# A change to a kernel

A Trainium2 kernel in raw Bass. Each change is traced through the code before it is run; then its result is given, and at the end why.

## The inputs

The reference program's inputs, by name, type and shape:

~~~text
x: float32 [6250, 256]
src: int32 [100000]
dst: int32 [100000]
edge_weight1: float32 [100000, 1]
L0_gnn_mW1: float32 [513, 256]
L0_gnn_mb1: float32 [256]
L0_gnn_ln_g: float32 [256]
L0_gnn_ln_b: float32 [256]
L0_gnn_mW2: float32 [256, 256]
L0_gnn_mb2: float32 [256]
L0_gnn_uW1: float32 [512, 256]
L0_gnn_ub1: float32 [256]
L0_gnn_uW2: float32 [256, 256]
L0_gnn_ub2: float32 [256]
L0_ffn_router_w: float32 [8, 256]
L0_ffn_w1: float32 [8, 256, 256]
L0_ffn_b1: float32 [8, 256]
L0_ffn_w2: float32 [8, 256, 256]
L0_ffn_b2: float32 [8, 256]
~~~

## The kernel

This version passes the check below. Parts that the changes do not touch are left out, as marked.

~~~python
from contextlib import ExitStack
import numpy as np
import concourse.bass as bass
from concourse import mybir
from concourse.alu_op_type import AluOpType as ALU
f32, bf16, i32 = mybir.dt.float32, mybir.dt.bfloat16, mybir.dt.int32
i16 = mybir.dt.int16
ACT = mybir.ActivationFunctionType
AX = mybir.AxisListType
P = 128
N, D, E, X = 6250, 256, 100000, 8
KC = D // P
NB = 125
BK = N // NB
EC = E // NB
CQ = 4
CF = 2 * CQ
GC = 50
NG = EC // GC
SB = 10
NS = GC // SB
# ... lines 22 to 26 left out
G = ((E + NG * BK * (CQ - 1)) // CQ + BK * (CT - 1)) // CT
PAIRS = -(-G // 2)
TB = 4
TAILS = -(-PAIRS // TB)
TR = 2 * TB
TP = TAILS
# ... lines 33 to 52 left out
NP2 = BK // 2
K2 = 2
XT = 2 * -(-(K2 * N + X * (P - 1)) // (2 * P))
XW = D + 1
XD = 8
assert XT + 16 <= P
class Step:
    def __init__(self, it, unroll, c):
        self.it, self.unroll, self.c = it, unroll, c
    def __sub__(self, lag):
        return Step(self.it, self.unroll, self.c - lag)
    def __add__(self, lead):
        return Step(self.it, self.unroll, self.c + lead)
    def of(self, scale=1, add=0):
        const = scale * self.c + add
        return const if isinstance(self.it, int) else self.it * (scale * self.unroll) + const
    def per(self, d, scale=1, add=0):
        const = scale * (self.c // d) + add
        return const if isinstance(self.it, int) else self.it * (scale * self.unroll // d) + const
    def mod(self, k):
        return self.c % k
    def within(self, n):
        return not isinstance(self.it, int) or 0 <= self.c < n
def pipeline(eng, n, depth, unroll, step, enter=None, peel=1):
    first = max(peel, -(-depth // unroll))
    last = (n - 1) // unroll
    assert last > first
    for b in range(first):
        if enter:
            enter(b)
        for c in range(unroll):
            step(Step(0, unroll, b * unroll + c))
    with eng.Fori(0, last - first) as it:
        if enter:
            enter(it + first)
        for c in range(unroll):
            step(Step(it, unroll, first * unroll + c))
    for m in range(last * unroll, n + depth):
        if enter and m % unroll == 0:
            enter(m // unroll)
        step(Step(0, unroll, m))
def wait(eng, sem, value):
    if isinstance(value, int) and value <= 0:
        return
    eng.wait_ge(sem, value)
# ... lines 98 to 101 left out
def gnn_moe_kernel(nc, x, src, dst, edge_w, mW1, mb1, ln_g, ln_b, mW2, mb2, uW1, ub1, uW2, ub2,
                   router_w, w1, b1, w2, b2, out):
    ctx = ExitStack()
    with ctx:
        def sb(name, shape, dt=f32):
            return ctx.enter_context(nc.sbuf_tensor(name, shape, dt))
        def sem(name):
            return ctx.enter_context(nc.semaphore(name))
        ctx.enter_context(nc.allow_non_contiguous_dma(reason="small vectors laid along partitions"))
# ... lines 111 to 117 stand in the diff
        srcd = nc.dram_tensor("tile_sources", (1, G * P), bf16).ap()
        wtd = nc.dram_tensor("tile_weights", (3, G * P), bf16).ap()
        tabd = nc.dram_tensor("tile_blocks", (2, P, TABP), i32).ap()
        ablk = sb("ablk", [P, BK, 3, D], bf16)
        agg = sb("agg", [P, BK, D])
        rec = sb("rec", [P, G, 2])
# ... lines 124 to 128 left out
        ident = sb("ident", [P, P])
# ... lines 130 to 134 left out
        ps = ctx.enter_context(nc.psum_tensor("ps", [P, 8, 512], f32))
# ... lines 136 to 144 left out
        e = slice(0, NB)
# ... lines 146 to 155 left out
        nch, lc, before, delta, step_of, lcp, fresh = [chunks() for _ in range(7)]
# ... lines 157 to 171 left out
        onesh = cut(P // 2, dt=bf16)
# ... lines 173 to 183 left out
        W1ab = cut(KC * 2 * D, "p (k n) -> p k n", k=KC)
        mb1b = cut(D)
        atmp = mb1b
        lng = cut(KC)
        lnb = cut(KC)
        late = at[0]
        w1c = cut(D)
        wcp = cut(3 * D // 2, "p (k n) -> p k n", dt=bf16, k=3)
        uout = work[:, late:late + KC * 2 * NB].rearrange("p (k u n) -> p k u n", k=KC, u=2)
        mbp = cut(D // 2, dt=bf16)
        uW1h = cut(KC * D, "p (k n) -> p k n", k=KC)
# ... lines 195 to 208 left out
        prods = prod.rearrange("p r c b -> p (r c b)")
# ... lines 210 to 252 left out
        sorted_ps = sem("columns_sorted")
        staged = sem("chunks_staged")
# ... lines 255 to 262 left out
        cols_tr = sem("columns_turned")
        rel_copied = sem("rel_copied")
# ... lines 265 to 276 left out
        hn_tr = sem("hn_tr")
        hnT_ready = sem("hnT_ready")
        ab_ready = sem("ab_ready")
        b_copied = sem("ab_copied")
        c2_ready = sem("second_part")
        c3_ready = sem("third_part")
        a_taken = sem("a_taken")
        b_stored = sem("b_stored")
        u_in = sem("u_in")
        u_ps = sem("u_ps")
# ... lines 287 to 292 stand in the diff
                sp.dma_start(srci[e], src.rearrange("(p c) -> p c", p=NB)).then_inc(src_in, 16)
                sp.dma_start(dsti[e], dst.rearrange("(p c) -> p c", p=NB)).then_inc(edges_in, 16)
                sp.dma_start(dwt[e], edge_w.rearrange("(p c) o -> p (c o)", p=NB)).then_inc(edges_in, 16)
                sp.wait_ge(zeros_set, 1)
                zeros = rec[0:TP, :, :].rearrange("p g f -> p (g f)")[:, 0:CT * CF * TR // 2]
                for k in range(2):
                    for p in TPARTS:
                        sp.dma_start(recd[k * (CH // 2):(k + 1) * (CH // 2), :].rearrange("(t r) f -> t (r f)", t=TP)[p],
                                     zeros[p]).then_inc(zeros_out, 16)
                xv = x.rearrange("(t p) f -> p t f", p=NB)
                for t in range(0, BK, 10):
                    for p in PARTS:
                        sp.dma_start(agg[p, t:t + 10, :], xv[p, t:t + 10, :]).then_inc(x_in, 16)
                for h in range(2):
                    sp.dma_start(W1ab[:, :, h * D:(h + 1) * D],
# ... lines 308 to 314 left out
                sp.dma_start(uW1h, uW1[0:D, :].rearrange("(k p) n -> p k n", p=P)).then_inc(u_in, 16)
# ... lines 316 to 320 left out
                sp.dma_start(ablk[NB:P, :, :, :].rearrange("p b k n -> p b (k n)"), row).then_inc(wcol_in, 16)
                sp.wait_ge(blk_ready, 2)
                sp.dma_start(tabd.rearrange("h p k -> p h k"), tblki).then_inc(blk_out, 16)
                def stores(t):
                    sp.wait_ge(b_copied, 2 * (t + 1))
                    for p in PARTS:
                        sp.dma_start(dstd[t * NB + p.start:t * NB + p.stop, :], agg[p, t, :]).then_inc(b_stored, 16)
# ... lines 328 to 340 stand in the diff
                sp.wait_ge(pads_set, 2)
                tabline = tabd.rearrange("h p k -> h (p k)")
                sp.dma_start(tabrow[:, PADT:PADT + P * TABP], tabline[0:1]).then_inc(blk_in, 16)
                sp.dma_start(tabdve[:, PADD:PADD + P * TABP], tabline[1:2]).then_inc(blk_in, 16)
                for k in range(4):
                    sp.wait_ge(rows_ready, k + 1)
# ... lines 347 to 352 stand in the diff
                sp.wait_ge(blk_in, 32)
                sp.wait_ge(rows_out, 128)
            @block.gpsimd
            def _(pool):
                nc.gpsimd.memset(rec[:, :, :], 0.0).then_inc(zeros_set, 1)
                nc.gpsimd.iota(iota_f[:, :], pattern=[[1, P]], base=0, channel_multiplier=0,
                               allow_small_or_imprecise_dtypes=True).then_inc(consts, 1)
                nc.gpsimd.memset(onesf, 1.0).then_inc(consts, 1)
                nc.gpsimd.memset(ident[:, :], 0.0).then_inc(consts, 1)
                nc.gpsimd.memset(onesh, 1.0).then_inc(consts, 1)
# ... lines 363 to 365 left out
                nc.gpsimd.iota(pidn[:, :], pattern=[[1, 1]], base=0, channel_multiplier=1,
                               allow_small_or_imprecise_dtypes=True).then_inc(consts, 1)
                nc.gpsimd.iota(gidx, pattern=[[1, TABP]], base=0, channel_multiplier=TABP,
                               allow_small_or_imprecise_dtypes=True).then_inc(consts, 1)
                nc.gpsimd.iota(jj, pattern=[[0, NG], [P, KQ]], base=0, channel_multiplier=1,
                               allow_small_or_imprecise_dtypes=True).then_inc(consts, 1)
                nc.gpsimd.iota(spare, pattern=[[SPARE, NG]], base=CH, channel_multiplier=0,
                               allow_small_or_imprecise_dtypes=True).then_inc(consts, 1)
                pool.wait_ge(consts, 11)
                nc.gpsimd.affine_select(out=ident[:, :], in_=ident[:, :], compare_op=ALU.not_equal, fill=1.0,
                                        base=0, pattern=[[-1, P]], channel_multiplier=1).then_inc(consts, 1)
                nc.gpsimd.affine_select(out=tri, in_=onesf, compare_op=ALU.is_gt, fill=0.0,
                                        base=0, pattern=[[1, P]], channel_multiplier=-1).then_inc(consts, 1)
# ... lines 379 to 385 left out
                o, h = slice(0, 1), slice(0, 65)
                after(nc.gpsimd.tensor_copy(wcp[o, 0], w1c[o]))
                after(nc.gpsimd.tensor_tensor(w1c[o], w1c[o], wcp[o, 0], ALU.subtract))
                after(nc.gpsimd.tensor_copy(wcp[o, 1], w1c[o]))
                after(nc.gpsimd.tensor_tensor(w1c[o], w1c[o], wcp[o, 1], ALU.subtract))
                nc.gpsimd.tensor_copy(wcp[o, 2], w1c[o]).then_inc(wcol_ready, 1)
                after(nc.gpsimd.memset(mbp[h], 0.0))
                for k in range(3):
                    row = slice(32 * k, 32 * k + 1)
                    after(nc.gpsimd.tensor_copy(part[h], mb1b[h]))
                    nc.gpsimd.tensor_copy(mbp[row], part[row]).then_inc(bias_ready, 1)
                    pool.wait_ge(bias_ready, k + 1)
                    if k < 2:
                        after(nc.gpsimd.tensor_tensor(mb1b[h], mb1b[h], part[h], ALU.subtract))
                pool.wait_ge(home_ready, 1)
                pool.wait_ge(zeros_out, 64)
                for g in range(NG):
# ... lines 403 to 408 stand in the diff
                for i in range(RG):
                    pool.wait_ge(scat[i], 16 * KQ * (NG // RG))
                for p in TPARTS:
                    nc.gpsimd.dma_start(recl[p], recd[0:CH, :].rearrange("(t r) f -> t (r f)", t=TP)[p]).then_inc(recl_in, 16)
# ... lines 413 to 416 left out
            def _(dve):
# ... lines 418 to 432 left out
                link(v.tensor_scalar(blkf[e], blkf[e], RND, None, ALU.subtract))
                dve.wait_ge(consts, 14)
                for g in range(NG - 1):
                    block_one_hots(g)
                dve.wait_ge(zeros_out, 64)
                block_one_hots(NG - 1)
# ... lines 439 to 466 left out
                v.tensor_tensor(tt[64:65], lc[64:65, :, 0:BK], step_of[64:65, :, 0:BK], ALU.subtract).then_inc(lc_ready, 1)
# ... lines 468 to 499 left out
                def positions(g):
                    dve.wait_ge(rank_ps, g + 1)
                    for s in range(NS + 1):
                        if s < NS:
# ... lines 504 to 506 left out
                        if s > 0:
                            dve.wait_ge(rank_taken, g * NS + s)
                            link(v.tensor_reduce(out=pos[e, (s - 1) * SB:s * SB], in_=prod[e, (s - 1) % 2], axis=AX.X, op=ALU.add))
# ... lines 510 to 517 left out
                def operands(g, s):
                    m = g * NS + s
                    r = m % RI
                    wait(dve, sorted_ps, m - RI + 1)
                    wait(dve, lov_ready, m - 1)
                    wait(dve, w_ready, m - 1)
                    cols = slice(s * SB, (s + 1) * SB)
# ... lines 525 to 530 left out
                    v.tensor_tensor(lov[e, r, :, 0, :], lo1[e, m % 2],
                                    val[e, g * GC + s * SB:g * GC + (s + 1) * SB, 0:1].to_broadcast([NB, SB, LO]),
                                    ALU.mult).then_inc(lov_ready, 1)
# ... lines 534 to 540 stand in the diff
                def node_parts(m):
                    if m % 2 == 1 and m >= 3:
                        second((m - 3) // 2)
                    if m % 2 == 0 and m >= 4:
                        third((m - 4) // 2)
# ... lines 546 to 556 left out
                for g in range(NG):
                    for s in range(NS - 2):
                        operands(g, s)
                        node_parts(g * NS + s)
                    if g + 1 < NG:
                        positions(g + 1)
                    operands(g, NS - 2)
                    node_parts(g * NS + NS - 2)
                    if g + 1 < NG:
                        split_a()
                    operands(g, NS - 1)
                    node_parts(g * NS + NS - 1)
                    if g + 1 < NG:
                        dve.wait_ge(lov_ready, (g + 1) * NS)
                        split_b()
                for t in range(BK - LATE - 1, BK - 5):
                    third(t - 1)
                    second(t)
# ... lines 575 to 578 left out
                    v.tensor_scalar(lnbb[:, k], onesf, lnb[:, k:k + 1], None, ALU.mult).then_inc(w2g_ready, 1)
                dve.wait_ge(w2m_ready, 1)
                for k in range(KC):
# ... lines 582 to 591 stand in the diff
                link(v.tensor_scalar(relt.bitcast(i32), packi, 13, None, ALU.arith_shift_right))
                link(v.tensor_scalar(packi, packi, (1 << 13) - 1, None, ALU.bitwise_and))
                link(v.tensor_copy(dstt, packi))
# ... lines 595 to 599 left out
                link(v.tensor_tensor(wres, pairs[:, :, 1], rowf[:, 1], ALU.subtract))
                link(v.tensor_copy(rowf[:, 2], wres))
                dve.sem_inc(rows_ready, 1)
                link(v.tensor_tensor(wres, wres, rowf[:, 2], ALU.subtract))
                v.tensor_copy(rowf[:, 3], wres).then_inc(rows_ready, 1)
                dve.wait_ge(cols_tr, 2)
# ... lines 606 to 611 stand in the diff
                    act.wait_ge(tt_ps, NG // 2 * (h + 1))
                    nc.scalar.activation(tt[0:NC, NG // 2 * h:NG // 2 * (h + 1), :],
                                         ps[0:NC, 6 + h, 0:NG // 2 * BK].rearrange("p (g b) -> p g b", b=BK),
                                         ACT.Copy).then_inc(tt_ready, 1)
                def mean(t):
                    nc.scalar.activation(ps[e, 7, 0:D], agg[e, t, :], ACT.Copy, scale=-1.0 / D,
                                         accum_out=negm[e, t:t + 1]).then_inc(stat_mean, 1)
                def spread(t):
                    act.wait_ge(stat_mean, t + 1)
                    wait(act, stat_sq, t)
                    nc.scalar.activation(ps[e, 7, D:2 * D], agg[e, t, :], ACT.Square, bias=negm[e, t:t + 1],
                                         accum_out=sqs[e, t:t + 1]).then_inc(stat_sq, 1)
                def normal(t):
                    nc.scalar.activation(agg[e, t, :], agg[e, t, :], ACT.Identity, bias=sqs[e, t:t + 1],
# ... lines 626 to 643 stand in the diff
                def weights(m):
                    wait(act, sorted_ps, m - RI + 1)
                    act.wait_ge(lo_ready, m + 1)
                    for c in range(SB):
                        last = nc.scalar.activation(lov[e, m % RI, c, 1, :], lo1[e, m % 2, c, :], ACT.Copy,
# ... lines 649 to 664 left out
                normal(0)
                weights(0)
                for m in range(NG * NS):
                    if m + 1 < NG * NS:
                        weights(m + 1)
                    if m % NS == NS - 1:
                        g = m // NS
                        act.wait_ge(sorted_ps, m + 1)
                        wait(act, scat[g % RG], 16 * KQ * (g // RG))
                        nc.scalar.activation(stage[:, g % RG, :].rearrange("p (n f) -> p f n", f=2),
                                             ps[:, 5, 0:2 * LO].rearrange("p (f n) -> p f n", f=2), ACT.Copy).then_inc(staged, 1)
                    t = m // 2
                    if m % 2 == 0:
                        turned(t)
                        if t > 0:
                            second(t - 1)
                    else:
# ... lines 682 to 699 stand in the diff
                def position_sums(g):
                    wait(pe, rank_taken, g * NS)
                    for s in range(NS):
                        for j in range(s * NS, s * NS + NS):
                            t_.matmul(ps[:, s, (j - s * NS) * CB * BK:(j + 1 - s * NS) * CB * BK],
                                      ahead[0:65, j:j + 1].to_broadcast([65, P]),
                                      tt[0:65, g, :].unsqueeze(1).to_broadcast([65, CB, BK]), start=(j == s * NS), stop=False)
                    for s in range(NS):
                        cols = ps[:, s, 0:SB * BK].rearrange("p (c r b) -> p c r b", r=CB, b=BK)
                        t_.matmul(cols[:, :, 1, :], onesh[e, :],
                                  one_hot(g)[e, s * SB:(s + 1) * SB, :].rearrange("p (c r) b -> p c r b", r=CB)[:, :, 0, :],
                                  start=False, stop=False)
                    for s in range(NS):
                        last = t_.matmul(ps[:, s, 0:SB * BK], trib[e, :],
# ... lines 714 to 717 left out
                for g in range(NG):
                    pe.wait_ge(oh_ready, g + 1)
                    h, at_g = g // (NG // 2), g % (NG // 2) * BK
                    for c in range(GC):
                        w = NC - 1 - c // CB
                        last = t_.matmul(ps[0:NC, 6 + h, at_g:at_g + BK], pick[e, w:w + NC], one_hot(g)[e, c, :],
                                         start=(c == 0), stop=(c == GC - 1))
                    last.then_inc(tt_ps, 1)
                for h in range(2):
                    pe.wait_ge(tt_ready, h + 1)
                    t_.matmul(ps[:, h, 0:NG // 2 * BK], onesh[0:NC, :],
                              tt[0:NC, NG // 2 * h:NG // 2 * (h + 1), :].rearrange("p g b -> p (g b)"),
# ... lines 730 to 752 stand in the diff
                pe.wait_ge(u_in, 16)
                pe.wait_ge(w_in, 16 * 8)
                pe.wait_ge(bias_ready, 3)
                for g in range(NG):
                    if g + 1 < NG:
                        position_sums(g + 1)
                    wait(pe, staged, g)
                    for s in range(NS):
                        m = g * NS + s
# ... lines 762 to 764 left out
                        for c in range(SB):
                            last = t_.matmul(ps[:, 5, 0:2 * LO], hi1[e, r, c, :],
                                             lov[e, r, c].rearrange("p f n -> p (f n)"),
                                             start=(s + c == 0), stop=(s * SB + c == GC - 1))
                        last.then_inc(sorted_ps, 1)
                        if m % 2 == 0:
# ... lines 771 to 778 stand in the diff
                    nc.tensor.matmul(ps[:, 0, 0:D], onesf, W2g[:, k], start=(k == 0), stop=(k == KC - 1))
                for k in range(KC):
# ... lines 781 to 788 stand in the diff
                    for k in range(TR):
# ... lines 790 to 795 stand in the diff
        NB8 = 4
        NEWTON = 3
# ... lines 798 to 800 left out
        sa = cut(RS * 2 * D, "p (r u n) -> p r u n", r=RS, u=2)
# ... lines 802 to 813 left out
        def messages():
            n_pairs, n_tails = PAIRS, TAILS
            own = []
            def sem(name):
                own.append(nc.alloc_semaphore(name=name))
                return own[-1]
# ... lines 820 to 834 left out
            with nc.Block() as block:
# ... lines 836 to 845 left out
                def _(pool):
                    def gather(m):
# ... lines 848 to 851 left out
                        for u in range(2):
                            c = (r * 2 + u)
                            pool.indirect_dma_start(bg[:, r, u, :], None, dstd,
                                                    bass.IndirectOffsetOnAxis(ap=stage_i[:, c:c + 1], axis=0)).then_inc(gath[r], 16)
# ... lines 856 to 860 left out
                def _(dve):
                    v = nc.vector
                    def stage_idx(m, pairs):
                        c = 2 * m.mod(RB)
                        n = min(2 * pairs, 2 * (n_pairs - m.c)) if isinstance(m.it, int) else 2 * pairs
                        v.tensor_copy(stage_i[:, c:c + n], rec[:, bass.ds(m.of(2), n), 1].bitcast(i32)).then_inc(idx_st, 1)
# ... lines 867 to 918 left out
                    def step(m):
# ... lines 920 to 924 left out
                        if isinstance(m.it, int) and m.c < AC:
                            v.memset(agg[:, m.c * (BK // AC):(m.c + 1) * (BK // AC), :], 0.0).then_inc(agg_clear, 1)
# ... lines 927 to 963 left out
                def _(act):
                    def step(m):
                        wait(act, pe_steps, m.of(1, 0))
                        a = m - LC
                        if a.within(n_pairs):
                            nc.scalar.activation(sT[:, a.mod(RT)].rearrange("p u k n -> p (u k n)"), ps[:, 3 + a.mod(2), :],
                                                 ACT.Copy).then_inc(sT_ready, 1)
# ... lines 971 to 992 left out
                def _(pe):
                    t_ = nc.tensor
# ... lines 995 to 1122 left out
        n_ = slice(0, NB)
        UA, U1, U2, UT, UL = 1, 2, 4, 5, 6
        def update(eng, step):
            pipeline(eng, NP2, UL, RH, step, peel=2)
        with nc.Block() as block:
            @block.sync
            def _(sp):
                sp.dma_start(uW1s, uW1[D:2 * D, :].rearrange("(k p) n -> p k n", p=P)).then_inc(uw_in, 16)
                sp.dma_start(uW2s, uW2.rearrange("(k p) n -> p k n", p=P)).then_inc(uw_in, 16)
# ... lines 1132 to 1138 stand in the diff
                def step(m):
                    a = m - UA
                    if a.within(NP2):
                        wait(sp, y1b_ready, a.of(1, -1))
                        sp.dma_start(un[a.mod(2)], ud[bass.ds(a.of(), 1)].rearrange("t p k u n -> (t p) k (u n)")).then_inc(un_in[a.mod(2)], 16)
                    s = m.mod(RP)
                    if m.within(NP2):
                        wait(sp, xh_ready, m.of(1, 1 - RP))
                        rows = x[bass.ds(m.of(2 * NB), 2 * NB), :].rearrange("(u p) f -> p u f", p=NB)
# ... lines 1148 to 1150 left out
                pipeline(sp, NP2, UA, RP, step, peel=2)
                for g in range(NP2 * XD // 2, XT, XD // 2):
                    d, o = min(XD // 2, XT - g), g % XD
                    sp.dma_start(xsv[:, g:g + d, :], padrow[:, o:o + d]).then_inc(xpads_out, 16)
# ... lines 1155 to 1160 left out
                sp.wait_ge(xpads_out, 16 * -(-XT // (XD // 2)))
            @block.gpsimd
            def _(pool):
                nc.gpsimd.memset(padrow, 0.0).then_inc(padrow_set, 1)
                pool.wait_ge(padrow_set, 1)
                nc.gpsimd.iota(padrow[:, :, D].bitcast(i32), pattern=[[P, XD]], base=K2 * N,
                               channel_multiplier=1).then_inc(padrow_set, 1)
                nc.gpsimd.memset(half3, -0.5).then_inc(half3_ready, 1)
                pool.wait_ge(half3_ready, 1)
                def step(m):
                    a = m - U2
                    if a.within(NP2):
                        pool.wait_ge(var3_ready, a.of(1, 1))
                        nc.gpsimd.tensor_tensor(mv3[n_, bass.ds(a.of(2), 2), 1], var3[a.mod(2)][n_], half3[n_], ALU.pow).then_inc(rstd3_ready, 1)
                update(pool, step)
            @block.vector
            def _(dve):
# ... lines 1178 to 1182 left out
                def step(m):
# ... lines 1184 to 1191 left out
                    if a.within(NP2):
# ... lines 1193 to 1202 left out
                        for u in range(2):
                            t = bass.ds(a.of(2, u), 1)
                            v.bn_stats(raw3[n_, u], agg[n_, t, :].rearrange("p t f -> p (t f)")).then_inc(raw3_ready, 1)
# ... lines 1206 to 1228 left out
            def _(act):
                act.wait_ge(uw_in, 64)
                act.wait_ge(rw_tr, 1)
                nc.scalar.activation(rws, ps[:, 7, 0:KC * X].rearrange("p (k e) -> p k e", k=KC), ACT.Copy).then_inc(rwT_ready, 1)
                def step(m):
                    if m.within(NP2):
                        wait_apart(act, agg_tr, m.of(1, -1), passed_act)
                        nc.scalar.activation(aggcp[m.mod(2)][n_], agg[n_, bass.ds(m.of(2), 2), :], ACT.Copy).then_inc(aggcp_ready, 1)
                    a = m - UA
                    if a.within(NP2):
                        act.wait_ge(agg_tr, a.of(1, 1))
                        wait(act, y1_ps, a.of(1, -1))
                        nc.scalar.activation(aggT[a.mod(2)], ps[:, a.mod(2), 0:4 * NB].rearrange("p (k n) -> p k n", k=KC),
                                             ACT.Copy).then_inc(aggT_ready, 1)
# ... lines 1243 to 1259 left out
                    if a.within(NP2):
                        wait_apart(act, lg_ps, a.of(1, 1), passed_act)
                        nc.scalar.activation(lg[n_, bass.ds(a.of(2), 2), :],
                                             ps[n_, 5, 0:2 * X].rearrange("p (u e) -> p u e", u=2), ACT.Copy).then_inc(lg_ready, 1)
                    a = m - UT
                    if a.within(NP2):
                        act.wait_ge(tb_tr, a.of(1, 1))
                        wait(act, lg_ps, a.of(1, -1))
                        nc.scalar.activation(tT[a.mod(2)], ps[:, 3, 0:4 * NB].rearrange("p (k n) -> p k n", k=KC),
                                             ACT.Copy).then_inc(tT_ready, 1)
                update(act, step)
            @block.tensor
            def _(pe):
                t_ = nc.tensor
# ... lines 1274 to 1350 left out
        with nc.Block() as block:
            @block.gpsimd
            def _(pool):
# ... lines 1354 to 1357 left out
                nc.gpsimd.iota(home, pattern=[[K2 * NB, BK], [1, K2]], base=0, channel_multiplier=K2).then_inc(iox_ready, 1)
# ... lines 1359 to 1361 left out
                nc.gpsimd.affine_select(out=tri2, in_=ones2, compare_op=ALU.is_gt, fill=0.0,
                                        base=0, pattern=[[1, P]], channel_multiplier=-1).then_inc(iox_ready, 1)
# ... lines 1364 to 1372 left out
            def _(dve):
# ... lines 1374 to 1384 left out
                v.tensor_tensor(lg[n_], lg[n_], wide(m1), ALU.subtract).then_inc(sh_ready, 1)
# ... lines 1386 to 1423 left out
                link(v.tensor_tensor(slot[n_].rearrange("p e k t -> p e (k t)"), slot[n_].rearrange("p e k t -> p e (k t)"),
                                     xbase[n_].unsqueeze(2).to_broadcast([NB, X, K2 * BK]), ALU.add))
                link(v.tensor_tensor(slotf, slotf, takf, ALU.mult))
                link(v.tensor_reduce(out=xposf[n_].rearrange("p k t -> p (k t)"),
                                     in_=slot[n_].rearrange("p e k t -> p (k t) e"), axis=AX.X, op=ALU.add))
# ... lines 1429 to 1434 left out
            def _(pe):
                t_ = nc.tensor
                pe.wait_ge(xcnt_ready, 1)
                t_.matmul(ps[:, 4, 0:X], tri2[n_, :], xcnt[n_], start=True, stop=True).then_inc(xpre_ready, 1)
                t_.matmul(ps[:, 5, 0:X], ones2[n_], xcnt[n_], start=True, stop=True).then_inc(xpre_ready, 1)
        XP = XT // 2
        RX, RY, RS = 8, 4, 4
        L1, L2H, L2 = 1, 2, 3
        cut(0, restart=True)
        ts = cut(RS * K2 * XW, "p (r k w) -> p r k w", r=RS, k=K2)
        tslot = cut(RS * K2, "p (r k) -> p r k", dt=i32, r=RS)
        xs = cut(RX * 2 * XW, "p (r u w) -> p r u w", r=RX, u=2)
# ... lines 1447 to 1450 left out
        hT = cut(2 * 2 * D, "p (r n) -> p r n", r=2)
        tsr = ts.bitcast(i32)
        xsr = xs.bitcast(i32)
        w1f = w1s.rearrange("p k e n -> p k (e n)")
# ... lines 1455 to 1460 stand in the diff
        xs_tr = sem("xs_tr")
        xsT_ready = sem("xsT_ready")
# ... lines 1463 to 1470 left out
        with nc.Block() as block:
            @block.sync
            def _(sp):
                for r in range(RS):
                    sp.wait_ge(ts_out[r], 16 * K2 * len(range(r, BK, RS)))
                def step(m):
                    r = m.mod(RX)
                    wait(sp, y_out[m.mod(RY)], m.per(RY, 32, -32))
                    sp.dma_start(xs[:, r], xsd[bass.ds(m.of(2 * P), 2 * P), :].rearrange("(u p) w -> p u w", p=P)).then_inc(xs_in[r], 16)
# ... lines 1480 to 1491 stand in the diff
                    if y.within(XP):
                        r = y.mod(RY)
                        wait_apart(pool, yb_ready, y.of(1, 1), passed_pool)
                        for u in range(2):
                            pool.indirect_dma_start(yd, bass.IndirectOffsetOnAxis(ap=xsr[:, y.mod(RX), u, D:XW], axis=0),
                                                    yb[:, r, u], None).then_inc(y_out[r], 16)
                pipeline(pool, XP, L2, RX, step)
# ... lines 1499 to 1501 left out
            def _(dve):
                v = nc.vector
                def route(m):
                    r = m.mod(RS)
                    wait(dve, ts_out[r], m.per(RS, 16 * K2, 0))
                    wait(dve, xt_added, m.of(1, 1 - RS))
                    t = bass.ds(m.of(), 1)
                    v.tensor_scalar(ts[n_, r, :, 0:D], agg[n_, t, :].to_broadcast([NB, K2, D]),
                                    mv3[n_, t, 1], mv3[n_, t, 0], ALU.mult, ALU.add).then_inc(ts_parts, 1)
                    v.tensor_copy(tsr[n_, r, :, D], home[n_, t, :].rearrange("p t k -> p (t k)"))
                    v.tensor_copy(tslot[n_, r], xposi[n_, t, :].rearrange("p t k -> p (t k)")).then_inc(ts_ready, 1)
# ... lines 1513 to 1519 stand in the diff
                    for j in range(2 * L2):
                        v.reg_mov(regs[j], 0 if isinstance(it, int) and it == 0 else regs[2 * RX + j])
                    v.load(regs[2 * L2:], tabrow[0:1, bass.ds(it * (2 * RX) + PADT, 2 * RX)])
                    offs[:] = [v.snap(r, min_val=0, max_val=(X - 1) * D) for r in regs]
                def step(m):
                    b = m.c % RX if isinstance(m.it, int) else m.c - RX
                    a = m - L1
                    if a.within(XP):
                        dve.wait_ge(h_ps, a.of(1, 1))
                        wait(dve, hg_ready, a.of(1, 0))
                        for u in range(2):
                            o = offs[2 * (b + L2 - L1) + u]
                            last = v.tensor_tensor(hb[:, u], ps[:, 1, u * D:(u + 1) * D], b1b[:, bass.ds(o, D)], ALU.add)
                        last.then_inc(hb_ready, 1)
                    a = m - L2
                    if a.within(XP):
# ... lines 1536 to 1538 left out
                        for u in range(2):
                            o = offs[2 * b + u]
                            last = v.tensor_tensor(yb[:, r, u], ps[:, 3, u * D:(u + 1) * D], b2b[:, bass.ds(o, D)], ALU.add)
                        last.then_inc(yb_ready, 1)
                pipeline(dve, XP, L2, RX, step, enter)
            @block.scalar
            def _(act):
                def step(m):
                    if m.within(XP):
                        act.wait_ge(xs_tr, m.of(1, 1))
                        wait(act, h_ps, m.of(1, -1))
                        nc.scalar.activation(xsT[:, m.mod(2)], ps[:, 0, :], ACT.Copy).then_inc(xsT_ready, 1)
# ... lines 1551 to 1556 left out
                    if a.within(XP):
                        act.wait_ge(h_tr, a.of(1, 1))
                        wait(act, y_ps, a.of(1, -1))
                        nc.scalar.activation(hT[:, a.mod(2)], ps[:, 2, :], ACT.Copy).then_inc(hT_ready, 1)
                pipeline(act, XP, L2, RX, step)
            @block.tensor
            def _(pe):
                t_ = nc.tensor
# ... lines 1565 to 1621 left out
        with nc.Block() as block:
# ... lines 1623 to 1633 left out
            def _(act):
# ... lines 1635 to 1641 left out
                for r in range(RF):
                    act.wait_ge(o_out[r], 32 * len(range(r, NP2, RF)))
# ... lines 1644 to 1675 left out
~~~

## The check

Each version is built for the chip and then run in the instruction-level simulator with its race detector on. The run must end, and the outputs must be finite and agree with the reference within bounds. A version can fail by a data race, a semaphore race, a deadlock, NaN or inf, wrong values, a read of memory that it has not written, or a refusal by the build. The simulator fills memory that was never written with NaN and refuses most reads of bytes that still belong to an earlier tile.

## Change 1, to the kernel above

~~~diff
--- before.py
+++ after.py
@@ -111,7 +111,7 @@
         recd = nc.dram_tensor("edge_records", (CH + NG * SPARE, CF), f32).ap()
         dstd = nc.dram_tensor("dst_half", (N, D), f32).ap()
         wcd = nc.dram_tensor("edge_weight_column", (3, D), bf16).ap()
-        xsd = nc.dram_tensor("routed_tokens", (XT * P, XW), f32).ap()
+        xsd = nc.dram_tensor("routed_tokens", (XT * P + 8 * (P - NB), XW), f32).ap()
         yd = nc.dram_tensor("expert_rows", (K2 * N + XD * P, D), f32).ap()
         xtabd = nc.dram_tensor("tile_experts", (P, 1), i32).ap()
         ud = nc.dram_tensor("update_node_half", (NP2, P, KC, 2, NB), f32).ap()
@@ -287,6 +287,16 @@
         u_copied = sem("u_copied")
         u_stored = sem("u_stored")
         LATE = BK - NG * NS // 2
+        MID = BK - 2
+        uouts = [uout, prods[:, 0:KC * 2 * NB].rearrange("p (k u n) -> p k u n", k=KC, u=2)]
+        def late(t):
+            return t >= BK - LATE
+        def ab_bank(t):
+            return 4 if late(t) and t % 2 else 6
+        def u_bank(t):
+            return 5 if late(t) and t % 2 else 7
+        def u_buffer(t):
+            return uouts[t // 2 % 2 if late(t) else 0]
         with nc.Block() as block:
             @block.sync
             def _(sp):
@@ -328,13 +338,13 @@
                     if t % 2:
                         sp.wait_ge(u_copied, t + 1)
                         sp.dma_start(ud[t // 2].rearrange("p k u n -> p (k u n)"),
-                                     uout.rearrange("p k u n -> p (k u n)")).then_inc(u_stored, 16)
+                                     u_buffer(t).rearrange("p k u n -> p (k u n)")).then_inc(u_stored, 16)
                 for t in range(BK - LATE):
                     stores(t)
                 sp.wait_ge(sorted_ps, EC // SB)
                 sp.dma_start(W2raw.rearrange("p (k n) -> p k n", k=KC),
                              mW2.rearrange("(k p) n -> p k n", p=P)).then_inc(w2_in, 16)
-                for t in range(BK - LATE, BK):
+                for t in range(BK - LATE, MID):
                     stores(t)
                 sp.wait_ge(scat_done, 1)
                 sp.wait_ge(blk_out, 16)
@@ -347,6 +357,8 @@
                     line = srcd if k == 0 else wtd[k - 1:k, :]
                     for p in TPARTS:
                         sp.dma_start(line.rearrange("a (t n) -> (a t) n", t=TP)[p], rowf[p, k]).then_inc(rows_out, 16)
+                for t in range(MID, BK):
+                    stores(t)
                 sp.wait_ge(b_stored, 32 * BK)
                 sp.wait_ge(u_stored, 16 * NP2)
                 sp.wait_ge(wcol_in, 16)
@@ -403,6 +415,11 @@
                     i = g % RG
                     pool.wait_ge(staged, g + 1)
                     for k in range(KQ):
+                        m = (g + 1) * NS + k // 3
+                        if m < NG * NS and k % 3 == 0:
+                            pool.wait_ge(sorted_ps, m + 1)
+                        elif m < NG * NS and k % 3 == 1:
+                            pool.wait_ge(ab_ready if m % 2 else hn_tr, m // 2 + 1)
                         nc.gpsimd.indirect_dma_start(
                             recd, bass.IndirectOffsetOnAxis(ap=home[:, g, k:k + 1], axis=0),
                             stage[:, i, k * CF:(k + 1) * CF], None).then_inc(scat[i], 16)
@@ -534,7 +551,7 @@
                 def second(t):
                     dve.wait_ge(b_copied, 2 * (t + 1))
                     wait(dve, c3_ready, t)
-                    v.tensor_tensor(atmp[e], ps[e, 6, 0:D], ablk[e, t, 0], ALU.subtract).then_inc(a_taken, 1)
+                    v.tensor_tensor(atmp[e], ps[e, ab_bank(t), 0:D], ablk[e, t, 0], ALU.subtract).then_inc(a_taken, 1)
                 def third(t):
                     dve.wait_ge(c2_ready, t + 1)
                     v.tensor_tensor(ablk[e, t, 2], atmp[e], ablk[e, t, 1], ALU.subtract).then_inc(c3_ready, 1)
@@ -582,10 +599,9 @@
                     v.scalar_tensor_tensor(out=W2c[:, k], in0=ps[:, 0, 0:D], scalar=-1.0 / D, in1=W2g[:, k],
                                            op0=ALU.mult, op1=ALU.add)
                 link(v.tensor_tensor(b2c[:, :], b2c[:, :], ps[:, 1, 0:D], ALU.add))
-                for t in range(BK - 5, BK):
+                for t in range(BK - 5, MID):
                     third(t - 1)
                     second(t)
-                third(BK - 1)
                 dve.wait_ge(recl_in, 32)
                 pairs = recl.rearrange("p (n f) -> p n f", f=2)
                 link(v.tensor_copy(packi, pairs[:, :, 0]))
@@ -606,6 +622,10 @@
                 for h in range(2):
                     v.tensor_copy(rec[:, :, 1].bitcast(i32).rearrange("p (t k) -> p k t", k=TR)[:, 4 * h:4 * h + 4, :],
                                   ps[:, 2 + h, 0:4 * TP].rearrange("p (k t) -> p k t", k=4)).then_inc(dst_copied, 1)
+                for t in range(MID, BK):
+                    third(t - 1)
+                    second(t)
+                third(BK - 1)
             @block.scalar
             def _(act):
                 for h in range(2):
@@ -626,18 +646,18 @@
                                          scale=mv1[e, t, 1:2]).then_inc(hn_ready, 1)
                 def turned(t):
                     act.wait_ge(hn_tr, t + 1)
-                    nc.scalar.activation(agg[:, t, 0:KC * NB], ps[:, 7, 0:KC * NB], ACT.Copy).then_inc(hnT_ready, 1)
+                    nc.scalar.activation(agg[:, t, 0:KC * NB], ps[:, u_bank(t), 0:KC * NB], ACT.Copy).then_inc(hnT_ready, 1)
                 def update_half(t):
                     act.wait_ge(u_ps, t + 1)
                     if t % 2 == 0:
-                        wait(act, u_stored, 16 * (t // 2))
-                    nc.scalar.activation(uout[:, :, t % 2, :], ps[:, 7, D:D + KC * NB].rearrange("p (f n) -> p f n", f=KC),
+                        wait(act, u_stored, 16 * (t // 2 - (t // 2 > (BK - LATE) // 2)))
+                    nc.scalar.activation(u_buffer(t)[:, :, t % 2, :], ps[:, u_bank(t), D:D + KC * NB].rearrange("p (f n) -> p f n", f=KC),
                                          ACT.Copy).then_inc(u_copied, 1)
                 def halves(t):
                     act.wait_ge(ab_ready, t + 1)
                     act.wait_ge(rank_taken, NS * (min((3 * D * (t + 1) - 1) // (GC * BK), NG - 2) + 1))
-                    nc.scalar.activation(ablk[e, t, 0], ps[e, 6, 0:D], ACT.Copy).then_inc(b_copied, 1)
-                    nc.scalar.activation(agg[e, t, :], ps[e, 6, D:2 * D], ACT.Copy).then_inc(b_copied, 1)
+                    nc.scalar.activation(ablk[e, t, 0], ps[e, ab_bank(t), 0:D], ACT.Copy).then_inc(b_copied, 1)
+                    nc.scalar.activation(agg[e, t, :], ps[e, ab_bank(t), D:2 * D], ACT.Copy).then_inc(b_copied, 1)
                 def second(t):
                     act.wait_ge(a_taken, t + 1)
                     nc.scalar.activation(ablk[e, t, 1], atmp[e], ACT.Copy).then_inc(c2_ready, 1)
@@ -682,18 +702,23 @@
                         normal(t + 1)
                         update_half(t)
                         halves(t)
+                normal(BK - LATE + 1)
+                turned(BK - LATE)
                 for t in range(BK - LATE, BK):
-                    turned(t)
+                    if t == MID:
+                        act.wait_ge(cols_tr, 1)
+                        for h in range(2):
+                            nc.scalar.activation(rec[:, :, 0].rearrange("p (t k) -> p k t", k=TR)[:, 4 * h:4 * h + 4, :],
+                                                 ps[:, h, 0:4 * TP].rearrange("p (k t) -> p k t", k=4),
+                                                 ACT.Copy).then_inc(rel_copied, 1)
+                    if t + 1 < BK:
+                        turned(t + 1)
                     second(t - 1)
-                    if t + 1 < BK:
-                        normal(t + 1)
+                    if t + 2 < BK:
+                        normal(t + 2)
                     update_half(t)
                     halves(t)
                 second(BK - 1)
-                act.wait_ge(cols_tr, 1)
-                for h in range(2):
-                    nc.scalar.activation(rec[:, :, 0].rearrange("p (t k) -> p k t", k=TR)[:, 4 * h:4 * h + 4, :],
-                                         ps[:, h, 0:4 * TP].rearrange("p (k t) -> p k t", k=4), ACT.Copy).then_inc(rel_copied, 1)
             @block.tensor
             def _(pe):
                 t_ = nc.tensor
@@ -730,23 +755,29 @@
                               start=True, stop=True).then_inc(cnt_ps, 1)
                 def turn(t):
                     pe.wait_ge(hn_ready, t + 1)
-                    wait(pe, u_copied, t)
+                    if not late(t - 1):
+                        wait(pe, u_copied, t)
+                    elif late(t - 2):
+                        pe.wait_ge(u_copied, t - 1)
+                    else:
+                        pe.wait_ge(staged, NG)
                     for k in range(KC):
-                        last = t_.transpose(ps[:, 7, k * NB:(k + 1) * NB], agg[e, t, k * P:(k + 1) * P], ident[e, e])
+                        last = t_.transpose(ps[:, u_bank(t), k * NB:(k + 1) * NB], agg[e, t, k * P:(k + 1) * P], ident[e, e])
                     last.then_inc(hn_tr, 1)
                 def products(t):
                     hT = agg[:, t, 0:KC * NB].rearrange("p (k n) -> p k n", k=KC)
                     pe.wait_ge(hnT_ready, t + 1)
                     for f in range(KC):
                         for k in range(KC):
-                            last = t_.matmul(ps[:, 7, D + f * NB:D + (f + 1) * NB], uW1h[:, k, f * P:(f + 1) * P], hT[:, k, :],
+                            last = t_.matmul(ps[:, u_bank(t), D + f * NB:D + (f + 1) * NB], uW1h[:, k, f * P:(f + 1) * P], hT[:, k, :],
                                              start=(k == 0), stop=(k == KC - 1))
                     last.then_inc(u_ps, 1)
-                    wait(pe, a_taken, t)
-                    wait(pe, b_copied, 2 * t)
+                    last = t - late(t - 1)
+                    wait(pe, a_taken, last)
+                    wait(pe, b_copied, 2 * last)
                     for k in range(KC):
-                        t_.matmul(ps[e, 6, :], hT[:, k, :], W1ab[:, k, :], start=(k == 0), stop=False)
-                    t_.matmul(ps[e, 6, 0:D], onesh[0:65, e], mbp[0:65], start=False, stop=True).then_inc(ab_ready, 1)
+                        t_.matmul(ps[e, ab_bank(t), :], hT[:, k, :], W1ab[:, k, :], start=(k == 0), stop=False)
+                    t_.matmul(ps[e, ab_bank(t), 0:D], onesh[0:65, e], mbp[0:65], start=False, stop=True).then_inc(ab_ready, 1)
                 pe.wait_ge(tri_ready, 4)
                 pe.wait_ge(lc_ready, 2)
                 position_sums(0)
@@ -771,8 +802,9 @@
                             turn(m // 2)
                         else:
                             products(m // 2)
+                turn(BK - LATE)
                 for t in range(BK - LATE, BK - 5):
-                    turn(t)
+                    turn(t + 1)
                     products(t)
                 pe.wait_ge(w2g_ready, 2 * KC)
                 for k in range(KC):
@@ -781,8 +813,8 @@
                     last = nc.tensor.matmul(ps[:, 1, 0:D], lnbb[:, k], W2raw[:, k * D:(k + 1) * D],
                                             start=(k == 0), stop=(k == KC - 1))
                 last.then_inc(w2m_ready, 1)
-                for t in range(BK - 5, BK):
-                    turn(t)
+                for t in range(BK - 5, MID):
+                    turn(t + 1)
                     products(t)
                 pe.wait_ge(cols_ready, 1)
                 for q, cols in enumerate((relt, dstt)):
@@ -790,6 +822,10 @@
                         last = t_.transpose(ps[:, 2 * q + k // 4, k % 4 * TP:(k % 4 + 1) * TP], cols[:, k * P:(k + 1) * P],
                                             ident[0:TP, 0:TP])
                     last.then_inc(cols_tr, 1)
+                for t in range(MID, BK):
+                    if t + 1 < BK:
+                        turn(t + 1)
+                    products(t)
                 pe.wait_ge(dst_copied, 2)
         RE, RB, RS, RT, RO, RQ = 4, 8, 8, 4, 2, 8
         LP, LS, LX, LC, LM, LZ, LG = 1, 2, 4, 5, 8, 9, 10
@@ -1132,7 +1168,7 @@
                 sp.dma_start(ub1T, ub1.rearrange("(k p) -> p k", p=P)).then_inc(uw_in, 16)
                 sp.dma_start(rwr[0:X], router_w).then_inc(uw_in, 16)
                 sp.wait_ge(padrow_set, 2)
-                xsv = xsd.rearrange("(g p) f -> p g f", p=P)
+                xsv = xsd[0:XT * P, :].rearrange("(g p) f -> p g f", p=P)
                 def empty_slots(m):
                     half = padrow[:, XD // 2 * m.mod(2):XD // 2 * (m.mod(2) + 1)]
                     sp.dma_start(xsv[:, bass.ds(m.of(XD // 2), XD // 2), :], half).then_inc(xpads_out, 16)
@@ -1455,6 +1491,7 @@
         w2f = w2s.rearrange("p k e n -> p k (e n)")
         ts_parts = sem("ts_parts")
         ts_ready = sem("ts_ready")
+        ts_spare = sem("ts_spare")
         xt_added = sem("xt_added")
         ts_out = [sem(f"ts_out{r}") for r in range(RS)]
         xs_in = [sem(f"xs_in{r}") for r in range(RX)]
@@ -1480,12 +1517,16 @@
                 pipeline(sp, XP, 0, RX, step)
             @block.gpsimd
             def _(pool):
+                tail = slice(P // 4 * 3, P)
+                nc.gpsimd.memset(ts[tail], 0.0).then_inc(ts_spare, 1)
+                nc.gpsimd.iota(tslot[tail].rearrange("p r k -> p (r k)"), pattern=[[P - NB, RS * K2]],
+                               base=XT * P + tail.start - NB, channel_multiplier=1).then_inc(ts_spare, 1)
                 def route(m):
                     r = m.mod(RS)
                     wait_apart(pool, ts_ready, m.of(1, 1), passed_pool)
                     for k in range(K2):
-                        pool.indirect_dma_start(xsd, bass.IndirectOffsetOnAxis(ap=tslot[n_, r, k:k + 1], axis=0),
-                                                ts[n_, r, k], None).then_inc(ts_out[r], 16)
+                        pool.indirect_dma_start(xsd, bass.IndirectOffsetOnAxis(ap=tslot[:, r, k:k + 1], axis=0),
+                                                ts[:, r, k], None).then_inc(ts_out[r], 16)
                 pipeline(pool, BK, 0, RS, route)
                 def step(m):
                     y = m - L2
@@ -1513,7 +1554,9 @@
                     dve.wait_ge(ts_parts, m.of(1, 1))
                     v.tensor_tensor(agg[n_, t, :].rearrange("p t f -> p (t f)"), agg[n_, t, :].rearrange("p t f -> p (t f)"),
                                     ts[n_, r, 0, 0:D], ALU.add).then_inc(xt_added, 1)
-                pipeline(dve, BK, 0, RS, route)
+                dve.wait_ge(ts_spare, 2)
+                for t in range(BK):
+                    route(Step(0, RS, t))
                 regs = [v.alloc_register(f"expert_of_tile{j}") for j in range(2 * (RX + L2))]
                 offs = [None] * (2 * (RX + L2))
                 def enter(it):
~~~

### Trace

**Step 1. Hunks in order.**
- `xsd` gains `8 * (P - NB)` = 24 rows.
- `MID`, `uouts`, `late`, `ab_bank`, `u_bank`, `u_buffer` are defined. Late nodes alternate banks 6/4 and 7/5 and two SBUF buffers, the second in `prods`.
- SP: the update store reads `u_buffer(t)`; stores 48 and 49 move behind the row lines.
- Pool: scatters wait on `sorted_ps`, `ab_ready` or `hn_tr`.
- DVE: `second` reads `ab_bank(t)`; nodes 48 and 49 move behind the `dst_copied` work.
- ACT: banks and buffers change, the `u_stored` count changes, the late loop runs one turn ahead, and the rec copies move to t = 48.
- PE: `turn` and `products` change banks and waits; the late loop is skewed; the products of nodes 48 and 49 follow the column transposes.
- `xsv` is limited to `XT * P` rows.
- `ts_spare`, a Pool memset and iota on partitions 96..127, 128-row scatters, and a static DVE route loop are added.

**Step 2. Constants and names.** EC = 800, NG = 16, NS = 5 and BK = 50, so LATE = 50 - 40 = 10 and MID = 48. `late(t)` is true from t = 40. The integer `late = at[0]` is consumed by the `uout` slice before the function takes the name. In `products`, `last` is an instruction up to `last.then_inc(u_ps, 1)` and only then becomes a number, and `t - late(t - 1)` is an integer.

**Step 3. Banks 7 and 5.** Can `turn(41)` overwrite sorted columns in bank 5? `late(40)` is true and `late(39)` false, so PE takes `pe.wait_ge(staged, NG)`, which follows ACT's last read of bank 5. `turn(42)` writes bank 7 after `u_copied >= 41`, which is update half 40. `turn(49)` waits for 48, which is update half 47, the previous bank 5 user. `products(t)` writes behind `hnT_ready >= t + 1`, so ACT has finished reading the turned half of that bank. These banks hold.

**Step 4. Banks 6 and 4.** `products(41)` waits for a_taken 40 and b_copied 80 and writes bank 4. Its earlier readers were position sums of group 15, taken by DVE before the operands that fed the last columns; `staged >= 16` covers that. `products(42)` writes bank 6 after a_taken 41 and b_copied 82, so both node 40 readers are done. ACT and DVE are kept apart in a bank by `dve.wait_ge(b_copied, 2 * (t + 1))`. The column transposes use banks 0..3 only.

**Step 5. Could the skewed loops deadlock?** ACT at t = 40 needs `turn(41)`, which needs `normal(41)`, issued just before the loop. At t = 47 ACT does turned(48), second(46), normal(49), update 47 and halves 47. DVE's `second(47)` needs those halves, then DVE prepares the columns. PE has run `turn(48)` and `products(47)` and transposes. ACT at 48 sees `cols_tr >= 1`, copies and takes `turned(49)`, which follows PE's `turn(49)`, whose hn_ready 50 is already met. DVE's `third(47)` needs c2_ready 48, from `second(47)` in ACT's trip 48. The tail advances.

**Step 6. Pool's new waits.** The definition of KQ is left out. The bank 5 width suggests about 13, making `m` five consecutive steps of the next group. The largest `m` under the guard is 79, asking for `sorted_ps` 80 and `ab_ready` 40, both produced by PE in the main loop. ACT's stage of group g waits on the scatters of g - RG, which need columns no later than group g - RG + 1. PE reaches those first, so no printed cycle appears.

**Step 7. The update buffers.** What does each late write wait for? The line is `wait(act, u_stored, 16 * (t // 2 - (t // 2 > (BK - LATE) // 2)))`, with the threshold at 20.
- t = 40, pair 20, buffer 0: value 320, all of pairs 0..19.
- t = 42, pair 21, buffer 1: 21 > 20, value 320, so pair 20's store may still run.
- t = 44, pair 22, buffer 0: value 336, meant as "pair 20 has been stored".
- t = 46, pair 23, buffer 1: value 352; t = 48: value 368.

The old wait always named every store issued so far, since one buffer allowed only one in flight. Now two can be.

**Step 8. Can other increments meet 336?** SP issues pair 20 after `sp.wait_ge(u_copied, 42)` and pair 21 after `u_copied` 44. `stores` contains no wait on `u_stored`, and update halves 42 and 43 need only 320. Pair 21's DMA can therefore be issued before pair 20's has completed. Both use `.then_inc(u_stored, 16)` on the same semaphore. ACT's wait for 336 then counts sixteen increments from thirty-two possible ones.

Does the common SP queue put them in order? The Trainium skill's DMA page says completion is not FIFO per issuing engine, that each DMA engine adds its own increment, and that two DMAs in flight sharing one semaphore can satisfy a wait before the first has landed. So 336 can be made from part of pair 20 and part of pair 21, and ACT may overwrite `uouts[0]` while pair 20 is still being read.

**Step 9. Does anything else close that?** `b_copied`, `a_taken` and `hn_tr` come from compute engines and say nothing of the store. SP's `sp.wait_ge(u_stored, 16 * NP2)` is at the end. The messages and later stages use a semaphore per ring slot (`gath[r]`, `y_out[r]`, `ts_out[r]`), while this pair of buffers has only one. The defect stays open at t = 44, 46 and 48.

**Step 10. `prods` as second buffer.** It needs 2 * 2 * 125 = 500 elements. Its declaration is left out. DVE's last printed use is `positions(15)`, followed in DVE order by the operands ACT and PE consumed. Whether an unseen late view shares it cannot be told.

**Step 11. Routed rows.** Partition 125 gets `XT*P + 3*(r*K2+k)`, partition 127 two more; the maximum is XT*P + 23, inside the 24 added rows. The eight slots differ, and reuse of slot r is behind `wait(dve, ts_out[r], ...)`. Partitions 96..124 of the iota and memset are rewritten by DVE only after `dve.wait_ge(ts_spare, 2)`. The spare payload is zero, so it was written. `ts_out[r]` waits name all earlier DMAs of the slot: 32 per round. The static `Step(0, RS, t)` gives plain integers equal to the loop's.

**Step 12. Weighing.** Banks, the tail order and the spare rows hold on the printed lines. The shared `u_stored` count does not: from t = 44 a wait can be met by the wrong store's increments. The buffer overwrite is the data side of the same fault, but the ambiguous wait comes before it, so a semaphore race is the forecast. The remaining doubt is whether the checker treats stores from one queue as ordered.

Verdict before the run: it fails with a semaphore race (chance of passing: 27 in 100).

### Result

The version failed with a semaphore race.

~~~text
SemaphoreRace: SP (I-262) increments semaphore 166:u_stored from 336 to 352 and is not ordered after Activation (I-4548)'s wait for it >= 336, which can be met by SP (I-254) (incremented it to 336) and also by this update: on hardware the wait may pass after either.
~~~

## Trying a fix

Step 8 found it: I-254 (336) is pair 20's store, I-262 (352) pair 21's, and Activation I-4548 waits at t = 44. SP must order the second increment after the first; waiting before issue does so and keeps both buffers.

~~~diff
--- before.py
+++ after.py
@@ -338,4 +338,5 @@
                     if t % 2:
                         sp.wait_ge(u_copied, t + 1)
+                        wait(sp, u_stored, 16 * (t // 2))
                         sp.dma_start(ud[t // 2].rearrange("p k u n -> p (k u n)"),
                                      u_buffer(t).rearrange("p k u n -> p (k u n)")).then_inc(u_stored, 16)
~~~

Pair 21's store is now issued only after `u_stored` reaches 336, so its increments follow those that ACT counts; pairs 22 to 24 are treated alike. SP waits only for its own earlier store, which closes no cycle, and no semaphore is added. The final count stays 400. The remaining risk is a second fault that the race hid: a left-out late view over `prods`, or the new tail order and spare rows. These look sound where printed. Chance of passing: 77 in 100.

The patched version passed the check.

The run confirms that the added SP wait removes the race, and it showed no second fault; the patched version was not run on a chip. It cures the fault but orders more than needed: two update stores can no longer overlap, although ACT may still fill one buffer while the other is stored. For pair 24 the wait is unneeded, since no later ACT wait reads `u_stored`. The "must" of the try is too strong: a semaphore for each buffer would also remove the ambiguity, since each buffer's next store follows ACT's wait for its last one, and the two stores could still overlap. The `prods` buffer and spare rows were not tested alone.

## Why change 1 failed

The deciding rule: an increment that a wait does not count is safe when ordered after the wait or after the increments that it counts. Before the change the single buffer gave the first of these: ACT waited for all earlier stores before refilling it, and the next store followed that refill. Sharing the SP queue does not replace it, since by the skill's DMA page completion is not FIFO per issuing engine. By that page a chip could overwrite `uouts[0]` during the read (not run).

The trace in hindsight. The forecast was right, by the right cause. Steps 7 and 8 decided it, and both hold. Step 6 took KQ as about 13 from the width of bank 5, but that width is printed only as `2 * LO`, with `LO` left out, so it gives no number. With a KQ of 13, k stops at 12, so at m = 79 Pool asks for `sorted_ps` 80 alone and not for the `ab_ready` 40 that the step names; one wait fewer closes no cycle. Step 10 says that the declaration of `prods` is left out, but the line `prods = prod.rearrange("p r c b -> p (r c b)")` is printed; it is the declaration of `prod` that is left out. The result settles the closing doubt of step 12: the checker does not treat stores from one SP queue as completing in order. As the patched version keeps the banks, the moved tail, `prods` as second buffer and the spare rows unchanged and passes as a whole, those doubts are settled for the check, though not one by one.

To carry over. When one buffer with DMA stores becomes two and the wait is relaxed by one store, list which stores can be in flight at each wait. If two of them increment the same semaphore, a count meant for the older one proves nothing, even when both are issued from one queue, unless the later store's increments are ordered after that wait or after the older one's full count.
